# A change to a kernel

A Trainium2 kernel in raw Bass. Each change is traced through the code before it is run; then its result is given, and at the end why.

## The inputs

From the reference program:

~~~python
kernel_name = 'mk_seq_postln_d1_jaxref_r8_3d4cdb'
~~~

The reference program's inputs, by name, type and shape:

~~~text
L0_attn_hidden_states: float32 [4, 256, 512]
L0_attn_qkv_w: float32 [12288, 512]
L0_attn_out_w: float32 [512, 4096]
L0_attn_gate_w: float32 [4096, 512]
L0_attn_norm_w: float32 [4096]
L0_ffn_base_W: float32 [512, 512]
L0_ffn_base_b: float32 [512]
L0_ffn_router_W: float32 [15, 512]
L0_ffn_router_b: float32 [15]
L0_ffn_A: float32 [8, 16, 512]
L0_ffn_B: float32 [8, 512, 16]
L0_ffn_expert_map: int32 [15]
~~~

## The kernel

This version passes the check below.

~~~python
import numpy as np
import concourse.bass as bass
from concourse import mybir
from concourse.alu_op_type import AluOpType as ALU
from contextlib import ExitStack
FP32 = mybir.dt.float32
FP32R = mybir.dt.float32r
I32 = mybir.dt.int32
ACT = mybir.ActivationFunctionType
AX = mybir.AxisListType
P = 128
BATCH, SEQ, HID = 4, 256, 512
TOK = BATCH * SEQ
TT = TOK // P
HEADS, BLOCK = 32, 32
KT = HID // P
HG = 4
GROUPS = HEADS // HG
W = 512
SC = SEQ + P
NEXP, NROUTE, RANK = 8, 15, 16
AR = NEXP * RANK + 16
SCALING = 2.0
EPS = 1e-5
CHUNKS = (["q", "k", "v", "v", "v", "v", "g"] + ["q", "k", "o", "o", "o", "o", "g"]
          + ["q", "k", "g"] + ["q", "k", "g"])
NCH = len(CHUNKS)
QCH = [0, 7, 14, 17]
KCH = [1, 8, 15, 18]
GCH = [6, 13, 16, 19]
VCH, OCH = 2, 9
AHEAD = 10
RAW = 5
XCH = 2 * KT
TAIL_OCH, BASECH, BCH = 0, 4, 8
CONSTS = 7
NSTREAM = GROUPS * NCH + AHEAD
PROJ = ["q"] * 2 + ["k"] * 2 + ["v"] * TT + ["g"] * 2 + (["q"] * 2 + ["k"] * 2 + ["g"] * 2) * 3
NPROJ = len(PROJ)
NSILU = sum(j != "g" for j in PROJ)
NGATE = NPROJ - NSILU
QJOB, KJOB, GJOB, VJOB = [0, 14, 20, 26], [2, 16, 22, 28], [12, 18, 24, 30], 4
DVE_X = 3
TAIL_BANK = [4, 5, 0, 1, 2, 3, 6, 7]
def silu_no(i):
    return sum(j != "g" for j in PROJ[:i])
def gate_no(i):
    return sum(j == "g" for j in PROJ[:i])
def build(nc, stream, xt, x, decay, norm_w, base_b, lora_router, router_b, expert_map, ident_in, ones_in, fresh_in, out):
    ctx = ExitStack()
    with ctx:
        def sb(name, shape, dt=FP32):
            return ctx.enter_context(nc.sbuf_tensor(name, shape, dt))
        def sem(name):
            return ctx.enter_context(nc.semaphore(name))
        raw = sb("raw", [P, RAW, W])
        wh = sb("wh", [P, AHEAD, W], FP32R)
        wl = sb("wl", [P, AHEAD, W], FP32R)
        xh = sb("xh", [P, KT, TOK], FP32R)
        xl = sb("xl", [P, KT, TOK], FP32R)
        q2 = sb("q2", [P, 2, TOK], FP32R)
        qh, ql = q2[:, 0, :], q2[:, 1, :]
        kh = sb("kh", [P, TOK], FP32R)
        kl = sb("kl", [P, TOK], FP32R)
        vh = sb("vh", [P, TT, W], FP32R)
        vl = sb("vl", [P, TT, W], FP32R)
        s2 = sb("s2", [P, 2, BATCH, SC], FP32R)
        sh, sl = s2[:, 0, :, :], s2[:, 1, :, :]
        yh = sb("yh", [P, HG, TOK], FP32R)
        yl = sb("yl", [P, HG, TOK], FP32R)
        sig = sb("sig", [P, 2, W])
        gate = sb("gate", [P, 2, W])
        sfull = sb("sfull", [P, 2, W])
        sq = sb("sq", [P, 2, W])
        bb = sq[:, 0, :]
        sqacc = sb("sqacc", [P, 2, W])
        acc = sb("acc", [P, TT, HID])
        dec = sb("dec", [P, 2, SEQ])
        nw = sb("nw", [P, HEADS])
        ident = sb("ident", [P, P])
        ones = sb("ones", [P, 2])
        ar = sb("ar", [P, KT, AR])
        arh = sb("arh", [P, KT, AR], FP32R)
        arl = sb("arl", [P, KT, AR], FP32R)
        rb = sb("rb", [P, NROUTE])
        emap = sb("emap", [P, NROUTE], I32)
        fresh = sb("fresh", [P, HG * NROUTE])
        route = sb("route", [P, NEXP, NROUTE])
        rms = sb("rms", [P, TT])
        meansq = sb("meansq", [P, TT])
        warm = sb("warm", [P, TT])
        half_power = sb("half_power", [P, TT])
        stat = sb("stat", [P, 2 * TT, 6])
        mv = sb("mv", [P, 2 * TT, 2])
        var_eps = sb("var_eps", [P, 2 * TT])
        neg_mean = sb("neg_mean", [P, 2 * TT])
        rstd = sb("rstd", [P, 2 * TT])
        shift = sb("shift", [P, 2 * TT])
        prob = sb("prob", [P, HG, NROUTE])
        red = sb("red", [P, HG])
        top = sb("top", [P, HG, NEXP])
        above = sb("above", [P, HG, NROUTE])
        equal = sb("equal", [P, HG, NROUTE])
        taken = sb("taken", [P, HG, NROUTE])
        wexp = sfull[:, :, :].rearrange("p a n -> p (a n)")[:, 0:HG * NEXP * NROUTE]\
            .rearrange("p (t e i) -> p t e i", t=HG, e=NEXP)
        wsum = sb("wsum", [P, HG, NEXP])
        hw = sig[:, 0, :].rearrange("p (t n) -> p t n", t=HG)
        ps = ctx.enter_context(nc.psum_tensor("ps", [P, 8, W], FP32))
        PROJ_B, S_B, AO_B = 0, 4, 6
        x_in = [sem(f"x_in{i}") for i in range(XCH)]
        x_hi, x_lo, acc_zero = sem("x_hi"), sem("x_lo"), sem("acc_zero")
        raw_in = [sem(f"raw_in{i}") for i in range(RAW)]
        bias_in = sem("bias_in")
        dec_in = [sem(f"dec_in{i}") for i in range(2)]
        const_in = sem("const_in")
        stored = [sem(f"stored{t}") for t in range(TT)]
        split_hi, split_lo = sem("split_hi"), sem("split_lo")
        ar_hi, ar_lo = sem("ar_hi"), sem("ar_lo")
        proj_done, sig_done, silu_full = sem("proj_done"), sem("sig_done"), sem("silu_full")
        silu_hi, silu_lo, gate_done = sem("silu_hi"), sem("silu_lo"), sem("gate_done")
        s_parts = sem("s_parts")
        s_done, s_full, s_hi, s_lo = sem("s_done"), sem("s_full"), sem("s_hi"), sem("s_lo")
        att_done, sq_done, sq_added = sem("att_done"), sem("sq_done"), sem("sq_added")
        att_part, att_full = sem("att_part"), sem("att_full")
        y_full, y_hi, y_lo = sem("y_full"), sem("y_hi"), sem("y_lo")
        o_done, o_added = sem("o_done"), sem("o_added")
        ss_done, meansq_done, rms_done, power_set = sem("ss_done"), sem("meansq_done"), sem("rms_done"), sem("power_set")
        acc_scaled, x_added, dve_x_added, x1_done, stats_done = sem("acc_scaled"), sem("x_added"), sem("dve_x_added"), sem("x1_done"), sem("stats_done")
        affine_done, ln1_done, bias_added = sem("affine_done"), sem("ln1_done"), sem("bias_added")
        pool_step = sem("pool_step")
        tr_done, tr_hi, tr_lo = sem("tr_done"), sem("tr_hi"), sem("tr_lo")
        hl_done, shifted, exp_done, hw_done = sem("hl_done"), sem("shifted"), sem("exp_done"), sem("hw_done")
        ht_done, ht_hi, ht_lo = sem("ht_done"), sem("ht_hi"), sem("ht_lo")
        ffn_done, ffn_read, out_ready = sem("ffn_done"), sem("ffn_read"), sem("out_ready")
        dve_step = sem("dve_step")
        block = ctx.enter_context(nc.Block())
        def half(i):
            return slice(i * W, i * W + W)
        def tile(t):
            return slice(t * P, t * P + P)
        def att_banks(e, c0, c1):
            return ps[:, S_B + 2 * e:S_B + 2 * e + 2, c0:c1]
        def by_batch(ap):
            return ap.rearrange("p (b n) -> p b n", b=2)
        def f32(ap):
            return ap.bitcast(FP32)
        @block.sync
        def _(sp):
            def load(m):
                sp.dma_start(raw[:, m % RAW, :], stream[m]).then_inc(raw_in[m % RAW], 16)
            load(0)
            for c in range(XCH):
                sp.dma_start(acc[:, c, :], xt[c]).then_inc(x_in[c], 16)
            for m in range(1, RAW):
                load(m)
            for m in range(RAW, AHEAD):
                sp.wait_ge(split_lo, m - RAW + 1)
                load(m)
            for dst, src in ((nw[:, :], norm_w), (ident[:, :], ident_in), (ones[:, :], ones_in),
                             (rb[:, :], router_b.partition_broadcast(P)),
                             (emap[:, :], expert_map.partition_broadcast(P)), (ar[:, :, :], lora_router),
                             (fresh[:, :], fresh_in.partition_broadcast(P))):
                sp.dma_start(dst, src).then_inc(const_in, 16)
            with sp.Fori(0, GROUPS) as g:
                for j in range(NCH):
                    m0 = AHEAD + j
                    sp.wait_ge(split_lo, g * NCH + (m0 - RAW + 1))
                    src = stream[bass.ds(g * NCH + m0, 1), :, :].rearrange("a p n -> p (a n)")
                    sp.dma_start(raw[:, m0 % RAW, :], src).then_inc(raw_in[m0 % RAW], 16)
            for t in range(TT):
                m = NSTREAM + t
                if t == RAW:
                    sp.wait_ge(sq_added, 2 + 2 * HEADS)
                    sp.dma_start(bb, base_b.partition_broadcast(P)).then_inc(bias_in, 16)
                if t < RAW:
                    sp.wait_ge(split_lo, m - RAW + 1)
                else:
                    sp.wait_ge(dve_x_added, t - RAW + 1)
                sp.dma_start(raw[:, m % RAW, :], x[tile(t), :]).then_inc(raw_in[m % RAW], 16)
            for t in range(TT):
                sp.wait_ge(out_ready, t + 1)
                sp.dma_start(out[tile(t), :], acc[:, t, :]).then_inc(stored[t], 16)
            for t in range(TT):
                sp.wait_ge(stored[t], 16)
        def hl_bank(f, b):
            return ps[:, 6 - 2 * f + b, 0:2 * AR].rearrange("p (t n) -> p t n", t=2)
        def arrived(eng, g, m0):
            eng.wait_ge(raw_in[m0 % RAW], g * (16 * NCH // RAW) + 16 * (m0 // RAW + 1))
        @block.scalar
        def _(act):
            def load_decay(h, slot):
                src = decay[bass.ds(h, 1), :, :].rearrange("a p n -> p (a n)")
                act.dma_start(dec[:, slot, :], src).then_inc(dec_in[slot], 16)
            def split_chunk(g, u):
                arrived(act, g, AHEAD + u)
                s = CHUNKS[:u].count("g")
                if CHUNKS[u] != "o":
                    jobs = {"q": QJOB[s] + 2, "k": KJOB[s] + 2, "v": VJOB + TT, "g": GJOB[s] + 2}[CHUNKS[u]]
                    act.wait_ge(proj_done, g * NPROJ + jobs)
                elif not isinstance(g, int):
                    act.wait_ge(o_done, g * TT)
                nc.scalar.activation(wh[:, u % AHEAD, :], raw[:, (AHEAD + u) % RAW, :], ACT.Copy)\
                    .then_inc(split_hi, 1)
            def front(g, i):
                n = silu_no(i)
                act.wait_ge(proj_done, g * NPROJ + (i + 1))
                if n >= 2 or not isinstance(g, int):
                    act.wait_ge(silu_lo, g * NSILU + (n - 1))
                nc.scalar.activation(sig[:, n % 2, :], ps[:, PROJ_B + i % 4, :], ACT.Sigmoid).then_inc(sig_done, 1)
            def back(g, i, dst):
                n = silu_no(i)
                act.wait_ge(silu_full, g * NSILU + (n + 1))
                nc.scalar.activation(dst, sig[:, n % 2, :], ACT.Copy).then_inc(silu_hi, 1)
            def gate_half(g, s, e):
                i = GJOB[s] + e
                act.wait_ge(proj_done, g * NPROJ + (i + 1))
                if s > 0 or not isinstance(g, int):
                    act.wait_ge(y_lo, g * (2 * HG) + (2 * (s - 1) + e + 1))
                nc.scalar.activation(gate[:, e, :], ps[:, PROJ_B + i % 4, :], ACT.Sigmoid).then_inc(gate_done, 1)
            def scores(g, s, batches):
                for b in batches:
                    act.wait_ge(s_full, g * (HG * BATCH) + (s * BATCH + b + 1))
                    nc.scalar.activation(sh[:, b, :], sfull[:, b % 2, 0:SC], ACT.Copy).then_inc(s_hi, 1)
            def attention(g, s):
                r = (s - 1) % HG
                for e in range(2):
                    act.wait_ge(att_done, g * (2 * HG) + (2 * (s - 1) + e + 1))
                    nc.scalar.activation(by_batch(sfull[:, e, 0:SEQ]), att_banks(e, SEQ, SC), ACT.Copy)\
                        .then_inc(att_part, 1)
                for e in range(2):
                    a = 2 * (s - 1) + e
                    act.wait_ge(att_full, g * (2 * HG) + (a + 1))
                    if a >= 2 or not isinstance(g, int) or g > 0:
                        act.wait_ge(sq_added, g * (2 * HG) + (a + 1))
                    nc.scalar.activation(by_batch(sq[:, e, :]), att_banks(e, 0, SEQ), ACT.Square).then_inc(sq_done, 1)
                for e in range(2):
                    act.wait_ge(y_full, g * (2 * HG) + (2 * (s - 1) + e + 1))
                    nc.scalar.activation(yh[:, r, half(e)], gate[:, e, :], ACT.Copy).then_inc(y_hi, 1)
            def group(g, first):
                for s in range(HG):
                    q, k = QJOB[s], KJOB[s]
                    front(g, q)
                    front(g, q + 1)
                    back(g, q, qh[:, half(0)])
                    front(g, k)
                    back(g, q + 1, qh[:, half(1)])
                    front(g, k + 1)
                    back(g, k, kh[:, half(0)])
                    back(g, k + 1, kh[:, half(1)])
                    if s == 0 and first:
                        for m in range(GCH[0], AHEAD):
                            split_first(m)
                    if s < 2:
                        split_chunk(g, QCH[s])
                        split_chunk(g, KCH[s])
                    if s > 0 or not first:
                        attention(g, s)
                    if s == 0:
                        for t in range(TT):
                            front(g, VJOB + t)
                            if t:
                                back(g, VJOB + t - 1, vh[:, t - 1, :])
                        back(g, VJOB + TT - 1, vh[:, TT - 1, :])
                    gate_half(g, s, 0)
                    gate_half(g, s, 1)
                    scores(g, s, range(BATCH))
                    load_decay(g * HG + (s + 2), s % 2)
                    for u in [range(VCH, GCH[0]), range(OCH, GCH[1]), (QCH[2], KCH[2]), (QCH[3], KCH[3])][s]:
                        split_chunk(g, u)
                    split_chunk(g, GCH[s])
            act.wait_ge(power_set, 1)
            nc.scalar.activation(warm[:, :], half_power[:, :], ACT.Sigmoid)
            def split_first(m):
                arrived(act, 0, m)
                nc.scalar.activation(wh[:, m, :], raw[:, m % RAW, :], ACT.Copy).then_inc(split_hi, 1)
            split_first(0)
            for c in range(XCH):
                act.wait_ge(x_in[c], 16)
                nc.scalar.activation(xh[:, c % KT, half(c // KT)], acc[:, c, :], ACT.Copy).then_inc(x_hi, 1)
            load_decay(0, 0)
            load_decay(1, 1)
            for m in range(1, GCH[0]):
                split_first(m)
            group(0, True)
            with act.Fori(1, GROUPS) as g:
                group(g, False)
            attention(GROUPS, 0)
            def scale_acc(t):
                nc.scalar.activation(acc[:, t, :], acc[:, t, :], ACT.Copy, scale=rms[:, t:t + 1]).then_inc(acc_scaled, 1)
            def normalize(n, done):
                act.wait_ge(affine_done, n + 1)
                nc.scalar.activation(acc[:, n % TT, :], acc[:, n % TT, :], ACT.Identity, scale=rstd[:, n:n + 1],
                                     bias=shift[:, n:n + 1]).then_inc(done, 1)
            def transposed(t):
                act.wait_ge(tr_done, t + 1)
                nc.scalar.activation(xh[:, :, tile(t)], ps[:, 4 + t % 2, :].rearrange("p (k n) -> p k n", k=KT),
                                     ACT.Copy).then_inc(tr_hi, 1)
            def exponent(f):
                act.wait_ge(shifted, f + 1)
                nc.scalar.activation(prob[:, :, :], prob[:, :, :], ACT.Exp).then_inc(exp_done, 1)
            def lora_transposed(f):
                act.wait_ge(ht_done, f + 1)
                nc.scalar.activation(qh[:, half(f)], ps[:, 6 + f, :], ACT.Copy).then_inc(ht_hi, 1)
            nc.scalar.activation(arh[:, :, :], ar[:, :, :], ACT.Copy).then_inc(ar_hi, 1)
            act.wait_ge(rms_done, 1)
            act.wait_ge(o_added, GROUPS * TT)
            for t in range(DVE_X, TT):
                scale_acc(t)
            normalize(0, ln1_done)
            normalize(1, ln1_done)
            transposed(0)
            transposed(1)
            normalize(2, ln1_done)
            normalize(3, ln1_done)
            transposed(2)
            transposed(3)
            normalize(4, ln1_done)
            normalize(5, ln1_done)
            transposed(4)
            transposed(5)
            normalize(6, ln1_done)
            normalize(7, ln1_done)
            transposed(6)
            transposed(7)
            exponent(0)
            lora_transposed(0)
            exponent(1)
            lora_transposed(1)
            for t in range(TT):
                normalize(TT + t, out_ready)
            for i in range(2):
                act.wait_ge(dec_in[i], 16 * (HEADS // 2 + 1))
        @block.vector
        def _(dve):
            def minus(dst, full, hi):
                return nc.vector.tensor_tensor(dst, full, f32(hi), ALU.subtract)
            def split_chunk(g, u):
                dve.wait_ge(split_hi, g * NCH + (AHEAD + u + 1))
                minus(wl[:, u % AHEAD, :], raw[:, (AHEAD + u) % RAW, :], wh[:, u % AHEAD, :])\
                    .then_inc(split_lo, 1)
            def front(g, i):
                n = silu_no(i)
                dve.wait_ge(sig_done, g * NSILU + (n + 1))
                nc.vector.tensor_tensor(sig[:, n % 2, :], ps[:, PROJ_B + i % 4, :], sig[:, n % 2, :], ALU.mult)\
                    .then_inc(silu_full, 1)
            def back(g, i, hi, lo):
                n = silu_no(i)
                dve.wait_ge(silu_hi, g * NSILU + (n + 1))
                minus(lo, sig[:, n % 2, :], hi).then_inc(silu_lo, 1)
            def mask(g, s, b):
                n = s * BATCH + b
                if n >= 2 or not isinstance(g, int):
                    dve.wait_ge(s_lo, g * (HG * BATCH) + (n - 1))
                dve.wait_ge(s_done, g * (HG * BATCH) + (n + 1))
                full, part = sfull[:, b % 2, :], ps[:, S_B + b, :]
                nc.vector.tensor_tensor(full[:, SEQ:W].rearrange("p (a n) -> p a n", a=2),
                                        part[:, SEQ:W].rearrange("p (a n) -> p a n", a=2),
                                        dec[:, s % 2, 0:P].unsqueeze(1).broadcast_to([P, 2, P]), ALU.mult)
                nc.vector.tensor_tensor(full[:, 0:SEQ], part[:, 0:SEQ], dec[:, s % 2, :], ALU.mult)\
                    .then_inc(s_parts, 1)
                dve.wait_ge(s_parts, g * (HG * BATCH) + (n + 1))
                nc.vector.tensor_tensor(full[:, SEQ:SC], full[:, SEQ:SC], full[:, SC:W], ALU.add).then_inc(s_full, 1)
            def scores_lo(g, s, b):
                dve.wait_ge(s_hi, g * (HG * BATCH) + (s * BATCH + b + 1))
                minus(sl[:, b, :], sfull[:, b % 2, 0:SC], sh[:, b, :]).then_inc(s_lo, 1)
            def scores(g, s):
                dve.wait_ge(dec_in[s % 2], g * (16 * HG // 2) + 16 * (s // 2 + 1))
                if s > 0 or not isinstance(g, int):
                    dve.wait_ge(att_full, g * (2 * HG) + 2 * s)
                for b in (0, 2):
                    mask(g, s, b)
                    mask(g, s, b + 1)
                    scores_lo(g, s, b)
                    scores_lo(g, s, b + 1)
            def attention(g, s):
                r = (s - 1) % HG
                for e in range(2):
                    dve.wait_ge(att_part, g * (2 * HG) + (2 * (s - 1) + e + 1))
                    nc.vector.tensor_tensor(att_banks(e, P, SEQ), att_banks(e, P, SEQ), by_batch(sfull[:, e, 0:SEQ]),
                                            ALU.add).then_inc(att_full, 1)
                for e in range(2):
                    a = 2 * (s - 1) + e
                    dve.wait_ge(sq_done, g * (2 * HG) + (a + 1))
                    dve.wait_ge(gate_done, g * NGATE + (a + 1))
                    h = g * HG + (s - 1)
                    scale = nw[:, h:h + 1] if isinstance(h, int) else nw[:, bass.ds(h, 1)]
                    nc.vector.scalar_tensor_tensor(out=by_batch(gate[:, e, :]), in0=att_banks(e, 0, SEQ), scalar=scale,
                                                   in1=by_batch(gate[:, e, :]), op0=ALU.mult, op1=ALU.mult)\
                        .then_inc(y_full, 1)
                for e in range(2):
                    a = 2 * (s - 1) + e
                    dve.wait_ge(sq_added, g * (2 * HG) + (a + 1))
                    nc.vector.tensor_tensor(sqacc[:, e, :], sqacc[:, e, :], sq[:, e, :], ALU.add)\
                        .then_inc(sq_added, 1)
                    dve.wait_ge(y_hi, g * (2 * HG) + (a + 1))
                    minus(yl[:, r, half(e)], gate[:, e, :], yh[:, r, half(e)]).then_inc(y_lo, 1)
            def output(g, t):
                dve.wait_ge(o_done, g * TT + (t - TT + 1))
                dve.wait_ge(o_added, g * TT + (t + 1 - TT))
                nc.vector.tensor_tensor(acc[:, t, :], acc[:, t, :], ps[:, AO_B + t % 2, :], ALU.add)\
                    .then_inc(o_added, 1)
            def group(g, first):
                for s in range(HG):
                    q, k = QJOB[s], KJOB[s]
                    front(g, q)
                    front(g, q + 1)
                    back(g, q, qh[:, half(0)], ql[:, half(0)])
                    front(g, k)
                    back(g, q + 1, qh[:, half(1)], ql[:, half(1)])
                    front(g, k + 1)
                    back(g, k, kh[:, half(0)], kl[:, half(0)])
                    back(g, k + 1, kh[:, half(1)], kl[:, half(1)])
                    if s == 0 and first:
                        for m in range(GCH[0], AHEAD):
                            split_first(m)
                    if s == 1 and not first:
                        output(g, 0)
                        output(g, 1)
                    if s < 2:
                        split_chunk(g, QCH[s])
                        split_chunk(g, KCH[s])
                    if s == 1 and not first:
                        for t in range(2, TT):
                            output(g, t)
                    if s > 0 or not first:
                        attention(g, s)
                    if s == 0:
                        for t in range(TT):
                            front(g, VJOB + t)
                            if t:
                                back(g, VJOB + t - 1, vh[:, t - 1, :], vl[:, t - 1, :])
                        back(g, VJOB + TT - 1, vh[:, TT - 1, :], vl[:, TT - 1, :])
                    scores(g, s)
                    for u in [range(VCH, GCH[0]), range(OCH, GCH[1]), (QCH[2], KCH[2]), (QCH[3], KCH[3])][s]:
                        split_chunk(g, u)
                    split_chunk(g, GCH[s])
            def split_first(m):
                dve.wait_ge(split_hi, m + 1)
                minus(wl[:, m, :], raw[:, m % RAW, :], wh[:, m, :]).then_inc(split_lo, 1)
            split_first(0)
            for c in range(XCH):
                dve.wait_ge(x_hi, c + 1)
                minus(xl[:, c % KT, half(c // KT)], acc[:, c, :], xh[:, c % KT, half(c // KT)]).then_inc(x_lo, 1)
            for m in range(1, GCH[0]):
                split_first(m)
            dve.wait_ge(const_in, CONSTS * 16)
            group(0, True)
            with dve.Fori(1, GROUPS) as g:
                group(g, False)
            attention(GROUPS, 0)
            steps = [0]
            dve.wait_ge(ar_hi, 1)
            minus(arl[:, :, :], ar[:, :, :], arh[:, :, :]).then_inc(ar_lo, 1)
            def link(ins):
                steps[0] += 1
                ins.then_inc(dve_step, 1)
                dve.wait_ge(dve_step, steps[0])
            def moments(n):
                link(nc.vector.bn_stats(stat[:, n, :], acc[:, n % TT, :]))
                nc.vector.bn_aggr(mv[:, n, :], stat[:, n, :]).then_inc(stats_done, 1)
            def first_residual(t):
                dve.wait_ge(o_done, (GROUPS - 1) * TT + t + 1)
                if t < DVE_X:
                    dve.wait_ge(dve_x_added, t + 1)
                else:
                    dve.wait_ge(x_added, t + 1 - DVE_X)
                nc.vector.scalar_tensor_tensor(out=acc[:, t, :], in0=ps[:, TAIL_BANK[t], :], scalar=rms[:, t:t + 1],
                                               in1=acc[:, t, :], op0=ALU.mult, op1=ALU.add).then_inc(x1_done, 1)
                dve.wait_ge(x1_done, t + 1)
                moments(t)
            def transposed(t):
                dve.wait_ge(tr_hi, t + 1)
                minus(xl[:, :, tile(t)], ps[:, 4 + t % 2, :].rearrange("p (k n) -> p k n", k=KT),
                      xh[:, :, tile(t)]).then_inc(tr_lo, 1)
            def router(f):
                dve.wait_ge(hl_done, f + 1)
                each = [P, HG, NROUTE]
                for b in range(2):
                    lg = hl_bank(f, b)[:, :, NEXP * RANK:NEXP * RANK + NROUTE]
                    link(nc.vector.tensor_tensor(prob[:, 2 * b:2 * b + 2, :], lg,
                                                 rb[:, :].unsqueeze(1).broadcast_to([P, 2, NROUTE]), ALU.add))
                link(nc.vector.tensor_reduce(red[:, :], prob[:, :, :], AX.X, ALU.max))
                nc.vector.tensor_tensor(prob[:, :, :], prob[:, :, :], red[:, :].unsqueeze(2).broadcast_to(each),
                                        ALU.subtract).then_inc(shifted, 1)
                dve.wait_ge(exp_done, f + 1)
                link(nc.vector.tensor_reduce(red[:, :], prob[:, :, :], AX.X, ALU.add))
                link(nc.vector.reciprocal(red[:, :], red[:, :]))
                link(nc.vector.tensor_tensor(prob[:, :, :], prob[:, :, :],
                                             red[:, :].unsqueeze(2).broadcast_to(each), ALU.mult))
                for q in range(HG):
                    link(nc.vector.max(top[:, q, :], prob[:, q, :]))
                eighth = top[:, :, NEXP - 1:NEXP].broadcast_to(each)
                link(nc.vector.tensor_tensor(above[:, :, :], prob[:, :, :], eighth, ALU.is_gt))
                link(nc.vector.tensor_tensor(equal[:, :, :], prob[:, :, :], eighth, ALU.is_equal))
                link(nc.vector.tensor_reduce(red[:, :], above[:, :, :], AX.X, ALU.add))
                link(nc.vector.tensor_tensor_scan(taken[:, :, :].rearrange("p t n -> p (t n)"), fresh[:, :],
                                                  equal[:, :, :].rearrange("p t n -> p (t n)"), 0.0,
                                                  ALU.mult, ALU.add))
                link(nc.vector.tensor_tensor(taken[:, :, :], taken[:, :, :],
                                             red[:, :].unsqueeze(2).broadcast_to(each), ALU.add))
                link(nc.vector.scalar_tensor_tensor(out=equal[:, :, :], in0=taken[:, :, :], scalar=float(NEXP),
                                                    in1=equal[:, :, :], op0=ALU.is_le, op1=ALU.mult))
                link(nc.vector.tensor_tensor(above[:, :, :], above[:, :, :], equal[:, :, :], ALU.add))
                link(nc.vector.tensor_tensor(prob[:, :, :], prob[:, :, :], above[:, :, :], ALU.mult))
                link(nc.vector.tensor_tensor(wexp[:, :, :, :],
                                             prob[:, :, :].unsqueeze(2).broadcast_to([P, HG, NEXP, NROUTE]),
                                             route[:, :, :].unsqueeze(1).broadcast_to([P, HG, NEXP, NROUTE]), ALU.mult))
                link(nc.vector.tensor_reduce(wsum[:, :, :], wexp[:, :, :, :], AX.X, ALU.add))
                for b in range(2):
                    two = slice(2 * b, 2 * b + 2)
                    nc.vector.tensor_tensor(
                        hw[:, two, :].rearrange("p t (e r) -> p t e r", e=NEXP),
                        hl_bank(f, b)[:, :, 0:NEXP * RANK].rearrange("p t (e r) -> p t e r", e=NEXP),
                        wsum[:, two, :].unsqueeze(3).broadcast_to([P, 2, NEXP, RANK]), ALU.mult).then_inc(hw_done, 1)
            def lora_transposed(f):
                dve.wait_ge(ht_hi, f + 1)
                minus(ql[:, half(f)], ps[:, 6 + f, :], qh[:, half(f)]).then_inc(ht_lo, 1)
            def second_residual(t):
                dve.wait_ge(ffn_done, t + 1)
                dve.wait_ge(bias_added, t + 1)
                nc.vector.tensor_tensor(acc[:, t, :], acc[:, t, :], ps[:, t % 4, :], ALU.add).then_inc(ffn_read, 1)
            def second_moments(t):
                dve.wait_ge(ffn_read, t + 1)
                moments(TT + t)
            for e in range(NEXP):
                link(nc.vector.tensor_scalar(route[:, e, :], emap[:, :], float(e), SCALING, ALU.is_equal, ALU.mult))
            dve.wait_ge(ss_done, 1)
            nc.vector.tensor_scalar(meansq[:, :], ps[:, 7, 0:TT], 1.0 / (HEADS * P), EPS, ALU.mult, ALU.add)\
                .then_inc(meansq_done, 1)
            dve.wait_ge(rms_done, 1)
            for t in range(DVE_X):
                m = NSTREAM + t
                arrived(dve, 0, m)
                dve.wait_ge(o_added, GROUPS * TT)
                nc.vector.scalar_tensor_tensor(out=acc[:, t, :], in0=acc[:, t, :], scalar=rms[:, t:t + 1],
                                               in1=raw[:, m % RAW, :], op0=ALU.mult, op1=ALU.add).then_inc(dve_x_added, 1)
            for t in range(4):
                first_residual(t)
            transposed(0)
            transposed(1)
            first_residual(4)
            first_residual(5)
            transposed(2)
            transposed(3)
            first_residual(6)
            first_residual(7)
            for t in range(4, TT):
                transposed(t)
            router(0)
            lora_transposed(0)
            for t in range(4):
                second_residual(t)
            router(1)
            for t in range(4):
                second_moments(t)
            lora_transposed(1)
            for t in range(4, TT):
                second_residual(t)
                second_moments(t)
        @block.gpsimd
        def _(pool):
            steps = [0]
            def link(ins):
                steps[0] += 1
                ins.then_inc(pool_step, 1)
                pool.wait_ge(pool_step, steps[0])
            def affine(n):
                pool.wait_ge(stats_done, n + 1)
                nc.gpsimd.tensor_scalar(neg_mean[:, n:n + 1], mv[:, n, 0:1], -1.0, None, ALU.mult)
                link(nc.gpsimd.tensor_scalar(var_eps[:, n:n + 1], mv[:, n, 1:2], EPS, None, ALU.add))
                link(nc.gpsimd.tensor_tensor(rstd[:, n:n + 1], var_eps[:, n:n + 1], half_power[:, 0:1], ALU.pow))
                nc.gpsimd.tensor_tensor(shift[:, n:n + 1], neg_mean[:, n:n + 1], rstd[:, n:n + 1], ALU.mult)\
                    .then_inc(affine_done, 1)
            def add_x(t):
                m = NSTREAM + t
                pool.wait_ge(acc_scaled, t + 1 - DVE_X)
                arrived(pool, 0, m)
                nc.gpsimd.tensor_tensor(acc[:, t, :], acc[:, t, :], raw[:, m % RAW, :], ALU.add).then_inc(x_added, 1)
            def add_bias(t):
                pool.wait_ge(bias_in, 16)
                pool.wait_ge(tr_done, t + 1)
                nc.gpsimd.tensor_tensor(acc[:, t, :], acc[:, t, :], bb, ALU.add).then_inc(bias_added, 1)
            nc.gpsimd.memset(half_power[:, :], -0.5).then_inc(power_set, 1)
            nc.gpsimd.memset(sqacc[:, :, :], 0.0).then_inc(sq_added, 2)
            pool.wait_ge(x_lo, XCH)
            nc.gpsimd.memset(acc[:, :, :], 0.0).then_inc(o_added, TT)
            pool.wait_ge(power_set, 1)
            pool.wait_ge(const_in, CONSTS * 16)
            pool.wait_ge(meansq_done, 1)
            nc.gpsimd.tensor_tensor(rms[:, :], meansq[:, :], half_power[:, :], ALU.pow).then_inc(rms_done, 1)
            add_x(3)
            add_x(4)
            for t in range(TT):
                affine(t)
                if t + 5 < TT:
                    add_x(t + 5)
            for t in range(TT):
                add_bias(t)
            for t in range(TT):
                affine(TT + t)
        @block.tensor
        def _(pe):
            def mm3(dst, wt, mv_, start, stop):
                nc.tensor.matmul(dst, wt[0], mv_[0], start=start, stop=False)
                nc.tensor.matmul(dst, wt[0], mv_[1], start=False, stop=False)
                return nc.tensor.matmul(dst, wt[1], mv_[0], start=False, stop=stop)
            def chunk_ready(g, n):
                pe.wait_ge(split_lo, g * NCH + (n + 1))
            def bank_free(g, i):
                j, back = (i - 4, 0) if i >= 4 else (i - 4 + NPROJ, 1)
                if back and isinstance(g, int):
                    return
                if PROJ[j] == "g":
                    pe.wait_ge(gate_done, g * NGATE + (gate_no(j) + 1 - back * NGATE))
                else:
                    pe.wait_ge(silu_full, g * NSILU + (silu_no(j) + 1 - back * NSILU))
            def project(g, i, c, e, ready=None):
                bank_free(g, i)
                r = c % AHEAD
                for k in range(KT):
                    if ready is not None:
                        ready(k)
                    last = mm3(ps[:, PROJ_B + i % 4, :], (wh[:, r, tile(k)], wl[:, r, tile(k)]),
                               (xh[:, k, half(e)], xl[:, k, half(e)]), k == 0, k == KT - 1)
                last.then_inc(proj_done, 1)
            def both_halves(g, i, c):
                chunk_ready(g, c)
                project(g, i, c, 0)
                project(g, i + 1, c, 1)
            def values(g):
                for k in range(KT):
                    chunk_ready(g, VCH + k)
                for t in range(TT):
                    i = VJOB + t
                    bank_free(g, i)
                    for k in range(KT):
                        r = (VCH + k) % AHEAD
                        last = mm3(ps[:, PROJ_B + i % 4, :], (xh[:, k, tile(t)], xl[:, k, tile(t)]),
                                   (wh[:, r, :], wl[:, r, :]), k == 0, k == KT - 1)
                    last.then_inc(proj_done, 1)
            def scores(g, s, batches):
                pe.wait_ge(silu_lo, g * NSILU + (silu_no(KJOB[s] + 1) + 1))
                for b in batches:
                    if b % 2 == 0 and (s > 0 or not isinstance(g, int)):
                        pe.wait_ge(y_full, g * (2 * HG) + (2 * (s - 1) + b // 2 + 1))
                    q0 = b * SEQ
                    mm3(ps[:, S_B + b, 0:SEQ], (kh[:, q0:q0 + P], kl[:, q0:q0 + P]),
                        (qh[:, q0:q0 + SEQ], ql[:, q0:q0 + SEQ]), True, True)
                    nc.tensor.matmul(ps[:, S_B + b, SEQ:W], kh[:, q0 + P:q0 + SEQ], q2[:, :, q0 + P:q0 + SEQ],
                                     start=True, stop=False)
                    nc.tensor.matmul(ps[:, S_B + b, SEQ:SC], kl[:, q0 + P:q0 + SEQ], qh[:, q0 + P:q0 + SEQ],
                                     start=False, stop=True).then_inc(s_done, 1)
            def attention(g, s):
                r = (s - 1) % HG
                hs = slice(r * P, r * P + P)
                if s == 1:
                    pe.wait_ge(silu_lo, g * NSILU + (silu_no(VJOB + TT - 1) + 1))
                pe.wait_ge(s_lo, g * (HG * BATCH) + s * BATCH)
                for e in range(2):
                    if e and s == 1 and not isinstance(g, int):
                        pe.wait_ge(o_added, g * TT + TT)
                    for b in (2 * e, 2 * e + 1):
                        bank = ps[:, S_B + b, :]
                        mm3(bank[:, 0:SEQ], (vh[:, 2 * b, hs], vl[:, 2 * b, hs]),
                            (sh[:, b, 0:SEQ], sl[:, b, 0:SEQ]), True, False)
                        nc.tensor.matmul(bank[:, P:SC], vh[:, 2 * b + 1, hs], s2[:, :, b, SEQ:SC],
                                         start=False, stop=False, skip_group_check=True)
                        last = nc.tensor.matmul(bank[:, P:SEQ], vl[:, 2 * b + 1, hs], sh[:, b, SEQ:SC],
                                                start=False, stop=True)
                    last.then_inc(att_done, 1)
            def output(g, t):
                if t < 2:
                    pe.wait_ge(y_lo, g * (2 * HG))
                else:
                    pe.wait_ge(o_added, g * TT + (t - 1))
                for hh in range(HG):
                    r = (OCH + hh) % AHEAD
                    last = mm3(ps[:, AO_B + t % 2, :], (yh[:, hh, tile(t)], yl[:, hh, tile(t)]),
                               (wh[:, r, :], wl[:, r, :]), hh == 0, hh == HG - 1)
                last.then_inc(o_done, 1)
            def group(g, first):
                for s in range(HG):
                    if s == 0 and first:
                        chunk_ready(g, 0)
                        project(g, 0, 0, 0, ready=lambda k: pe.wait_ge(x_lo, k + 1))
                        project(g, 1, 0, 1, ready=lambda k: pe.wait_ge(x_lo, KT + k + 1))
                    else:
                        both_halves(g, QJOB[s], QCH[s])
                    both_halves(g, KJOB[s], KCH[s])
                    if s == 1 and not first:
                        chunk_ready(g, OCH + HG - 1)
                        pe.wait_ge(s_full, g * (HG * BATCH) + BATCH)
                        for t in range(TT):
                            output(g, t)
                    if s > 0 or not first:
                        attention(g, s)
                    if s == 0:
                        values(g)
                    chunk_ready(g, GCH[s])
                    project(g, GJOB[s], GCH[s], 0)
                    project(g, GJOB[s] + 1, GCH[s], 1)
                    scores(g, s, range(BATCH))
            group(0, True)
            with pe.Fori(1, GROUPS) as g:
                group(g, False)
            def tail_output(t, heads):
                for hh in heads:
                    last = mm3(ps[:, TAIL_BANK[t], :], (yh[:, hh, tile(t)], yl[:, hh, tile(t)]),
                               (wh[:, TAIL_OCH + hh, :], wl[:, TAIL_OCH + hh, :]), hh == 0, hh == HG - 1)
                return last
            def sum_of_squares():
                pe.wait_ge(sq_added, 2 + 2 * HEADS)
                pe.wait_ge(y_full, 2 * HEADS)
                for t in range(TT):
                    last = nc.tensor.matmul(ps[:, 7, t:t + 1], sqacc[:, t // 4, tile(t % 4)], ones[:, 0:1],
                                            start=True, stop=True)
                last.then_inc(ss_done, 1)
            def transposed(t):
                pe.wait_ge(ln1_done, t + 1)
                if t >= 2:
                    pe.wait_ge(tr_lo, t - 1)
                for k in range(KT):
                    last = nc.tensor.transpose(ps[:, 4 + t % 2, tile(k)], acc[:, t, tile(k)], ident[:, :])
                last.then_inc(tr_done, 1)
            def router_and_lora(f):
                if f:
                    pe.wait_ge(tr_lo, TT)
                else:
                    pe.wait_ge(x1_done, TT)
                for q in range(4):
                    t = 4 * f + q
                    pe.wait_ge(tr_lo, t + 1)
                    for k in range(KT):
                        last = mm3(hl_bank(f, q // 2)[:, q % 2, :], (xh[:, k, tile(t)], xl[:, k, tile(t)]),
                                   (arh[:, k, :], arl[:, k, :]), k == 0, k == KT - 1)
                last.then_inc(hl_done, 1)
            def base(t):
                pe.wait_ge(tr_lo, t + 1)
                if t < 4:
                    pe.wait_ge(x1_done, t + 3)
                else:
                    pe.wait_ge(ffn_read, t - 3)
                for k in range(KT):
                    mm3(ps[:, t % 4, :], (xh[:, k, tile(t)], xl[:, k, tile(t)]),
                        (wh[:, BASECH + k, :], wl[:, BASECH + k, :]), k == 0, False)
            def lora(t):
                mm3(ps[:, t % 4, :], (qh[:, tile(t)], ql[:, tile(t)]), (wh[:, BCH, :], wl[:, BCH, :]),
                    False, True).then_inc(ffn_done, 1)
            def lora_transposed(f):
                pe.wait_ge(hw_done, 2 * f + 2)
                for q in range(4):
                    last = nc.tensor.transpose(ps[:, 6 + f, tile(q)], hw[:, q, :], ident[:, :])
                last.then_inc(ht_done, 1)
            pe.wait_ge(y_lo, 2 * (HEADS - 1))
            chunk_ready(GROUPS, TAIL_OCH + HG - 1)
            pe.wait_ge(gate_done, GROUPS * NGATE)
            first_heads = range(HG - 1)
            tail_output(2, first_heads)
            tail_output(3, first_heads)
            attention(GROUPS, 0)
            tail_output(4, first_heads)
            tail_output(5, first_heads)
            sum_of_squares()
            tail_output(0, first_heads)
            tail_output(1, first_heads)
            pe.wait_ge(y_lo, 2 * HEADS)
            for t in range(6):
                tail_output(t, [HG - 1]).then_inc(o_done, 1)
            pe.wait_ge(meansq_done, 1)
            tail_output(6, range(HG)).then_inc(o_done, 1)
            transposed(0)
            transposed(1)
            tail_output(7, range(HG)).then_inc(o_done, 1)
            pe.wait_ge(ar_lo, 1)
            chunk_ready(GROUPS, BCH)
            base(0)
            transposed(2)
            transposed(3)
            base(1)
            transposed(4)
            transposed(5)
            base(2)
            transposed(6)
            transposed(7)
            router_and_lora(0)
            base(3)
            router_and_lora(1)
            lora_transposed(0)
            pe.wait_ge(ht_lo, 1)
            for t in range(4):
                lora(t)
            for t in (4, 5, 6):
                base(t)
            lora_transposed(1)
            pe.wait_ge(ht_lo, 2)
            lora(4)
            lora(5)
            lora(6)
            base(7)
            lora(7)
def decay_tables():
    f = np.float32
    base = f(1.0 / 2.0 ** (8.0 / HEADS))
    factor = f(1.0 - 1 / (32 - 1 + 1e-05) + 1e-05)
    slope = (base ** (np.arange(HEADS, dtype=f) + f(1)) * factor).astype(np.float64)
    d = np.arange(SEQ)[None, :] - np.arange(P)[:, None]
    table = np.where(d >= 0, np.exp(-slope[:, None, None] * np.maximum(d, 0)), 0.0).astype(f)
    return np.concatenate([table, table[:2]], axis=0)
def kernel(L0_attn_hidden_states, L0_attn_qkv_w, L0_attn_out_w, L0_attn_gate_w, L0_attn_norm_w, L0_ffn_base_W,
           L0_ffn_base_b, L0_ffn_router_W, L0_ffn_router_b, L0_ffn_A, L0_ffn_B, L0_ffn_expert_map):
    from concourse import bacc
    from concourse.bass_utils import run_bass_kernel_spmd
    x = np.ascontiguousarray(L0_attn_hidden_states).reshape(TOK, HID)
    qkv = np.asarray(L0_attn_qkv_w).reshape(HEADS, 3, P, KT, P)
    gate = np.asarray(L0_attn_gate_w).reshape(HEADS, P, KT, P)
    def per_head(w):
        return w.transpose(0, 3, 2, 1).reshape(HEADS, P, W)
    wq, wk, wg = per_head(qkv[:, 0]), per_head(qkv[:, 1]), per_head(gate)
    wv = qkv[:, 2].reshape(GROUPS, HG, P, KT, P).transpose(0, 3, 4, 1, 2).reshape(GROUPS, KT, P, W)
    wo = np.asarray(L0_attn_out_w).reshape(HID, HEADS, P).transpose(1, 2, 0)
    xt = x.reshape(2, W, KT, P).transpose(0, 2, 3, 1).reshape(XCH, P, W)
    chunks = []
    for g in range(GROUPS):
        place = {"q": 0, "k": 0, "g": 0, "v": 0, "o": 0}
        for kind in CHUNKS:
            n = place[kind]
            place[kind] += 1
            if kind == "v":
                chunks.append(wv[g, n])
            elif kind == "o":
                chunks.append(wo[HG * (g - 1) + n] if g else np.zeros_like(wo[0]))
            else:
                chunks.append({"q": wq, "k": wk, "g": wg}[kind][HG * g + n])
    chunks += list(wo[HEADS - HG:])
    chunks += list(np.asarray(L0_ffn_base_W).reshape(HID, KT, P).transpose(1, 2, 0))
    chunks.append(np.asarray(L0_ffn_B).transpose(0, 2, 1).reshape(NEXP * RANK, HID))
    chunks.append(np.zeros_like(wo[0]))
    lora_router = np.zeros((P, KT, AR), np.float32)
    lora_router[:, :, :NEXP * RANK] = np.asarray(L0_ffn_A).reshape(NEXP * RANK, KT, P).transpose(2, 1, 0)
    lora_router[:, :, NEXP * RANK:NEXP * RANK + NROUTE] = \
        np.asarray(L0_ffn_router_W).reshape(NROUTE, KT, P).transpose(2, 1, 0)
    fresh = np.ones((HG, NROUTE), np.float32)
    fresh[:, 0] = 0.0
    arrays = {
        "stream": np.stack(chunks), "xt": xt, "x": x, "decay": decay_tables(),
        "norm_w": np.asarray(L0_attn_norm_w).reshape(HEADS, P).T,
        "base_b": np.asarray(L0_ffn_base_b), "lora_router": lora_router, "router_b": np.asarray(L0_ffn_router_b),
        "expert_map": np.asarray(L0_ffn_expert_map),
        "ident_in": np.eye(P, dtype=np.float32), "ones_in": np.ones((P, 2), np.float32), "fresh_in": fresh.reshape(-1),
    }
    arrays = {n: np.ascontiguousarray(a) for n, a in arrays.items()}
    nc = bacc.Bacc("TRN2", target_bir_lowering=False, num_devices=1, dynamic_dma_scratch_size=1024)
    args = {n: nc.dram_tensor(n, a.shape, mybir.dt.from_np(a.dtype), kind="ExternalInput").ap()
            for n, a in arrays.items()}
    out = nc.dram_tensor("out", (TOK, HID), FP32, kind="ExternalOutput").ap()
    build(nc, out=out, **args)
    r = run_bass_kernel_spmd(nc, [arrays], core_ids=[0])
    return r.results[0]["out"].reshape(L0_attn_hidden_states.shape)
~~~

## The check

Each version is built for the chip and then run in the instruction-level simulator with its race detector on. The run must end, and the outputs must be finite and agree with the reference within bounds. A version can fail by a data race, a semaphore race, a deadlock, NaN or inf, wrong values, a read of memory that it has not written, or a refusal by the build. The simulator fills memory that was never written with NaN and refuses most reads of bytes that still belong to an earlier tile.

## Change 1, to the kernel above

~~~diff
--- before.py
+++ after.py
@@ -41,7 +41,7 @@
 NGATE = NPROJ - NSILU
 QJOB, KJOB, GJOB, VJOB = [0, 14, 20, 26], [2, 16, 22, 28], [12, 18, 24, 30], 4
 DVE_X = 3
-TAIL_BANK = [4, 5, 0, 1, 2, 3, 6, 7]
+TAIL_BANK = [4, 5, 2, 3, 0, 1, 6, 7]
 def silu_no(i):
     return sum(j != "g" for j in PROJ[:i])
 def gate_no(i):
@@ -754,15 +754,17 @@
                 last.then_inc(ht_done, 1)
             pe.wait_ge(y_lo, 2 * (HEADS - 1))
             chunk_ready(GROUPS, TAIL_OCH + HG - 1)
+            pe.wait_ge(silu_full, GROUPS * NSILU)
+            first_heads = range(HG - 1)
+            tail_output(4, first_heads)
+            tail_output(5, first_heads)
             pe.wait_ge(gate_done, GROUPS * NGATE)
-            first_heads = range(HG - 1)
             tail_output(2, first_heads)
             tail_output(3, first_heads)
             attention(GROUPS, 0)
-            tail_output(4, first_heads)
-            tail_output(5, first_heads)
+            pe.wait_ge(y_full, 2 * HEADS - 1)
+            tail_output(0, first_heads)
             sum_of_squares()
-            tail_output(0, first_heads)
             tail_output(1, first_heads)
             pe.wait_ge(y_lo, 2 * HEADS)
             for t in range(6):
~~~

### Trace

1. The diff, in order.
 - `TAIL_BANK` becomes [4, 5, 2, 3, 0, 1, 6, 7]. Token tiles 2 and 3 move from PSUM banks 0, 1 to 2, 3, and tiles 4 and 5 move from 2, 3 to 0, 1.
 - A new wait on `silu_full`, with `tail_output(4)` and `tail_output(5)` ahead of the `gate_done` wait. `first_heads` is defined earlier.
 - After `attention(GROUPS, 0)`, a new `y_full` wait of 2*HEADS-1 = 63, with `tail_output(0, first_heads)` now before `sum_of_squares()`.

2. Are banks 0 and 1 free for the early tiles 4 and 5? `PROJ` has 4 + 8 + 2 + 18 = 32 jobs, 24 of them silu and 8 gates. Banks follow `PROJ_B + i % 4`, so the last k jobs 28 and 29 sit in banks 0 and 1, and the last gates 30 and 31 in banks 2 and 3. The last readers of banks 0 and 1 are the DVE multiplies `.then_inc(silu_full, 1)`, each after its Sigmoid through `sig_done`. 8 * 24 = 192 is the final count, so `pe.wait_ge(silu_full, GROUPS * NSILU)` covers both readers.

3. Tiles 2 and 3 now enter banks 2 and 3, whose last readers are the gate Sigmoids. `pe.wait_ge(gate_done, GROUPS * NGATE)` is 64, the last gate of the last group, and it still precedes them. Operands: `y_lo` at 62 covers heads 28 to 30 of `yh` and `yl`, and `chunk_ready(GROUPS, TAIL_OCH + HG - 1)` covers the weights. Those come before the moved calls too.

4. Does 63 on `y_full` free bank 4 for tile 0? DVE increments it twice per head, e = 0 then e = 1, so the 63rd is the last head's e = 0. That instruction reads `att_banks(0, 0, SEQ)`, banks 4 and 5, after `sq_done` (the Square read) and, earlier on DVE's chain, `att_part` and `att_full`. The e = 1 reads remaining are in banks 6 and 7. Bank 4 is therefore free. `sum_of_squares()` writes bank 7 after its own wait of 64, and tile 1 follows into bank 5.

5. Are the open accumulation groups kept apart? Tiles 0 to 5 occupy banks 4, 5, 2, 3, 0, 1, one each, and the final head is added with start false. The Trainium skill's PSUM page makes a first matmul clear bits across its whole bank; no second start lands in those banks before the last heads are added, since `sum_of_squares` uses bank 7.

6. Who reuses the tail banks next? `base(t)` writes `ps[:, t % 4, :]` with `k == 0` as start, after `pe.wait_ge(tr_lo, t + 1)` and `pe.wait_ge(x1_done, t + 3)`. Under the former map, bank 0 held tile 2, and `x1_done` of 3 meant tile 2 had been read; likewise 4, 5, 6 for tiles 3, 4, 5. Now bank 0 holds tile 4, whose read completes only at `x1_done` = 5, while `base(0)` still asks for 3.

7. Does another wait close that gap? Before `base(0)` PE runs `transposed(0)` and `transposed(1)`, needing `ln1_done` of 1 and 2, then `tail_output(7)`, `ar_lo` and `chunk_ready(GROUPS, BCH)`. `base(0)` adds `tr_lo` of 1. DVE's order is `first_residual(0..3)`, `transposed(0)`, `transposed(1)`, `first_residual(4)`. So `tr_lo` = 1 arrives before `first_residual(4)` is even issued. None of these waits implies `x1_done` = 5.

8. In the other direction, does `first_residual(4)` precede or wait for `base(0)`? It waits on `o_done` for tile 4 and `x_added` of 2, then reads `ps[:, TAIL_BANK[4], :]`, bank 0. Neither semaphore depends on `base(0)`. PE writing bank 0 and DVE reading bank 0 are unordered. On hardware the PSUM page also calls such same-bank access a collision.

9. `base(1)`: bank 1 holds tile 5 (read at `x1_done` = 6) but the wait is 4. `transposed(2)` and `transposed(3)` before it need only `tr_lo` of 1 and 2 and `ln1_done` of 3 and 4, and `transposed(4)` comes after. It has the same gap. `base(2)` and `base(3)` reuse the banks of tiles 2 and 3 with waits of 5 and 6, more than needed.

10. Other effects: the new waits rest on increments from work already independent of PE's later tail, so no cycle appears. Each of the two semaphores has one incrementing engine. Wrong values would follow from the overwrite, yet the unordered pair on bank 0 exists on every schedule and the detector meets it at that access. The forecast is a data race between `base(0)` and `first_residual(4)`.

Verdict before the run: it fails with a data race (chance of passing: 3 in 100).

### Result

The version failed with a data race.

~~~text
PsumBankConflict: PSUM bank conflict (core 0): DVE READ(ps) and the earlier PE WRITE(ps) both use PSUM bank 0, partitions 0-31, and nothing orders them: the earlier instruction is PE instruction #5146 and engine DVE is only synchronized with PE instructions through #5124.
Prior Instruction I-4140 :  PE Matmult out=[dt.float32@ps_set:[[4096, 128], [1, 512]]] in=[dt.float32r@wh_set+3584:[[5120, 128], [1, 512]], dt.float32r@xh_set+3072:[[4096, 128], [1, 128]]] start_tensor_calc=False stop_tensor_calc=False tile_size=(128, 128) tile_position=(0, 0) 
Current Instruction I-2207 : DVE TensorScalarPtr wait:S[x_added]>=2 out=[dt.float32@acc_set+2048:[[4096, 128], [1, 512]]] in=[dt.float32@ps_set:[[4096, 128], [1, 512]], dt.float32@rms_set+4:[[8, 128], [1, 1]], dt.float32@acc_set+2048:[[4096, 128], [1, 512]]] op0=AluOpType.mult reverse0=False op1=AluOpType.add reverse1=False apply_transpose=False is_tensor_scalar_addr=False is_scalar_tensor_tensor=True is_tensor_tensor_scan=False negate_second_output=False  update:S[x1_done]++1
~~~

## Trying a fix

Steps 6 to 9 found it: DVE's bank 0 read with `x_added` >= 2 is `first_residual(4)`, and PE #5146 belongs to `base(0)`, beyond #5124. The new `TAIL_BANK` made `t + 3` stale; `base(0)` needs `x1_done` 5 and `base(1)` needs 6.

~~~diff
--- before.py
+++ after.py
@@ -739,5 +739,5 @@
                 pe.wait_ge(tr_lo, t + 1)
                 if t < 4:
-                    pe.wait_ge(x1_done, t + 3)
+                    pe.wait_ge(x1_done, TAIL_BANK.index(t) + 1)
                 else:
                     pe.wait_ge(ffn_read, t - 3)
~~~

`TAIL_BANK.index(t) + 1` gives 5, 6, 3, 4, one past the tile each bank holds, so every tail read precedes its overwrite. The later waits risk a cycle, but `first_residual(4)` and `first_residual(5)` need only `o_done` through tile 5, the adds of x, and PE's `transposed(0)` and `transposed(1)`, all issued before `base(0)`. A hidden fault in the earlier tail calls remains possible; their waits of 192, 64 and 63 recount correctly. Chance of passing: 94 in 100.

The patched version passed the check.

The run confirms that the new wait orders `base(0)` and `base(1)` after the reads of tiles 4 and 5; the patched version was not run on a chip. The patch cures the fault and keeps the whole change. `base(0)` now waits for `first_residual(4)`. Remapping the banks of `base`, `lora` and `second_residual` together could keep the old counts.

## Why change 1 failed

A write into a PSUM bank that replaces a tile must be ordered after the last read of the tile that the bank holds. In the passing kernel banks 0 to 3 held tiles 2 to 5, so `t + 3` was exactly that count.

A chip could be harmed too: `base(0)` at k = 0 overwrites tile 4's sum if it comes first, and the PSUM page makes overlapping same-bank access an error with wrong data (not run).

The trace in hindsight. Steps 6 to 8 decided it, and they hold: the wait of 3 against the needed 5, then no other wait tying `base(0)` to `first_residual(4)`.

Step 9's second gap, `base(1)` on bank 1, follows from the code, but no run showed it alone, since the first conflict ended the failing run. The patched version closes both gaps with one line, and it lowers the waits of `base(2)` and `base(3)` from 5 and 6 to 3 and 4, which are the counts for tiles 2 and 3. The results do not test the early-bank waits of steps 2 to 4 separately. No step rested on left-out lines.

To carry over. When a bank table is permuted, recheck every later writer that picks its bank by another formula: its own wait, or another that orders it, must still reach the read of the tile that now sits there.
